# A change to a kernel

A Trainium2 kernel in raw Bass. Each change is traced through the code before it is run; then its result is given, and at the end why.

## The inputs

From the reference program:

~~~python
kernel_name = 'mk_recurrent_d1_jaxref_r4_c70a21'
~~~

The reference program's inputs, by name, type and shape:

~~~text
L0_attn_x: float32 [4, 1024, 256]
L0_attn_W_q: float32 [256, 256]
L0_attn_W_k: float32 [256, 256]
L0_attn_W_v: float32 [256, 256]
L0_attn_W_o: float32 [256, 256]
L0_ffn_wqkv: float32 [2, 256, 1536]
L0_ffn_q_scale: float32 [2, 64]
L0_ffn_k_scale: float32 [2, 64]
L0_ffn_wo: float32 [2, 512, 256]
L0_ffn_ln_g: float32 [2, 256]
L0_ffn_ln_b: float32 [2, 256]
L0_ffn_w1: float32 [2, 256, 1364]
L0_ffn_b1: float32 [2, 1364]
L0_ffn_w2: float32 [2, 682, 256]
L0_ffn_b2: float32 [2, 256]
~~~

## The kernel

This version passes the check below. Parts that the changes do not touch are left out, as marked.

~~~python
import numpy as np
import concourse.bass as bass
from concourse import mybir
from contextlib import ExitStack
F32 = mybir.dt.float32
F32R = mybir.dt.float32r
BF16 = mybir.dt.bfloat16
ALU = mybir.AluOpType
ACT = mybir.ActivationFunctionType
AX = mybir.AxisListType
P = 128
D = 256
# ... lines 13 to 16 left out
TPB = SEQ // P
SUP = 4
SUPERS = TILES // SUP
# ... lines 20 to 34 left out
HID = 682
HC = 6
QK_SCALE = 8.0
NEG = -1e30
WHOLE = HID // P
TAIL = HID - WHOLE * P
GATE_ROW = 64
TAIL_COL = 2 * WHOLE * P
ONE = 1
# ... lines 44 to 60 left out
def phase_project(nc, K, x, X, QKP, VA, wqk, wv):
    with ExitStack() as c:
# ... lines 63 to 88 left out
        mv_ready, ve_ready, rstd_ready = sem("p1_mv_ready"), sem("p1_ve_ready"), sem("p1_rstd_ready")
        xn_ready = sem("p1_xn_ready")
        xn_stored = [sem(f"p1_xn_stored{i}") for i in range(2)]
        t_ready, t_hi, t_lo = sem("p1_t_ready"), sem("p1_t_hi"), sem("p1_t_lo")
# ... lines 93 to 146 left out
        def _(pool):
            pool.sem_inc(part2, CG)
            def rstd_of(s, j):
                pool.wait_ge(mv_ready, ONE + (s + 1) * SUP)
                pool.sem_inc(K.passed, 1)
                pool.tensor_scalar(ve[:, j], mv[:, j, :, 1], 1e-5, None, ALU.add).then_inc(ve_ready, 1)
                pool.wait_ge(ve_ready, ONE + s + 1)
                pool.tensor_tensor(rstd[:, j], ve[:, j], K.mhalf[:, 0:SUP], ALU.pow).then_inc(rstd_ready, 1)
            def step(s, j, it, final):
                if not final:
                    rstd_of(s + 1, 1 - j)
                for g in range(CG):
                    pool.wait_ge(part1, ONE + s * CG + g + 1)
                    pool.tensor_tensor(parts[:, g, 2], rest[:, g], parts[:, g, 1],
                                       ALU.subtract).then_inc(part2, 1)
# ... lines 162 to 180 left out
        def _(act):
            act.wait_ge(w_loaded, ONE + 32)
            act.activation(whi[:, :, :], wst[:, :, :], ACT.Copy).then_inc(w_hi, 1)
            def hi_of(s, j):
                act.wait_ge(t_ready, ONE + s + 1)
                act.activation(thi[:, j], pT[:, :, :], ACT.Copy).then_inc(t_hi, 1)
            def step(s, j, it, final):
                for g in range(CG):
# ... lines 189 to 191 left out
                    act.activation(parts[:, g, 0], pQ[:, g], ACT.Copy).then_inc(part0, 1)
                    act.wait_ge(rest_ready, ONE + CG + u + 1)
                    act.activation(parts[:, g, 1], rest[:, g], ACT.Copy).then_inc(part1, 1)
# ... lines 195 to 198 left out
        def _(dve):
            start_at_one(dve, mine + K.stacks[3])
            dve.sem_inc(rest_ready, CG)
            dve.sem_inc(v_copied, 2)
            def moments(s, j, it):
# ... lines 204 to 207 left out
                dve.sem_inc(K.passed, 1)
                for n in range(SUP):
                    dve.bn_aggr(mv[:, j, n], stt[:, j, n]).then_inc(mv_ready, 1)
            def normalise(s, j, it):
                dve.wait_ge(xn_stored[j], ONE + it * 16)
                dve.wait_ge(rstd_ready, ONE + s + 1)
                for n in range(SUP):
                    ins = dve.tensor_scalar(xn[:, j, n], xin[:, j, n], mv[:, j, n, 0:1], rstd[:, j, n:n + 1],
                                            ALU.subtract, ALU.mult)
                ins.then_inc(xn_ready, 1)
            def lo_of(s, j):
                dve.wait_ge(t_hi, ONE + s + 1)
                dve.tensor_tensor(tlo[:, j], pT[:, :, :], thi[:, j].bitcast(F32), ALU.subtract).then_inc(t_lo, 1)
            def first():
                moments(0, 0, 0)
                normalise(0, 0, 0)
                dve.wait_ge(w_hi, ONE + 1)
                dve.tensor_tensor(wlo[:, :, :], wst[:, :, :], whi[:, :, :].bitcast(F32), ALU.subtract).then_inc(w_split, 1)
                lo_of(0, 0)
                dve.wait_ge(v_preset, ONE + 2)
            def step(s, j, it, final):
                if not final:
                    moments(s + 1, 1 - j, it + j)
                for g in range(CG):
                    if g == 1 and not final:
                        normalise(s + 1, 1 - j, it + j)
# ... lines 234 to 236 left out
                    dve.tensor_tensor(rest[:, g], pQ[:, g], parts[:, g, 0], ALU.subtract).then_inc(rest_ready, 1)
# ... lines 238 to 247 left out
        def _(pe):
            def transposes(s, j):
                pe.wait_ge(xn_ready, ONE + s + 1)
                pe.wait_ge(t_lo, ONE + s)
# ... lines 252 to 254 left out
                ins.then_inc(t_ready, 1)
# ... lines 256 to 258 left out
            def step(s, j, it, final):
                pe.wait_ge(t_lo, ONE + s + 1)
# ... lines 261 to 280 left out
def phase_causal(nc, K, QKP, VA, AO):
# ... lines 282 to 288 left out
    NEARLY = max(end for _, end in EARLY.values())
# ... lines 290 to 321 left out
    with ExitStack() as c:
# ... lines 323 to 360 left out
        def _(pool):
# ... lines 362 to 370 left out
            for s, n in K.starts:
                pool.sem_inc(s, n)
            def step(n, u, it, started, more):
                for i, k in enumerate(DIAGONAL):
                    for pair in range(2):
                        p = pr[:, k % 2, pair, :, 0:P]
                        pool.wait_ge(p_ready, ONE + 2 + n * 2 * NSTEP + 2 * k + pair + 1)
                        pool.sem_inc(K.passed, 1)
# ... lines 379 to 413 left out
        def _(pe):
# ... lines 415 to 446 left out
            def weighted(n, u, k):
# ... lines 448 to 455 left out
                last = j == (half + 1) * (TPB // 2) - 1
                for h in range(GH):
                    ins = pe.matmul(pO[h * VW:(h + 1) * VW, o:o + w], va[:, u, j, h * VW:(h + 1) * VW],
                                    pr[:, k % 2, h // 2, h % 2, 0:w], start=j == 0, stop=last)
# ... lines 460 to 506 left out
        def _(act):
# ... lines 508 to 519 left out
            def copy_out(n, half):
                act.wait_ge(pv_done, ONE + n * NSTEP + (TPB // 2, NSTEP)[half])
                act.activation(ot[:, half], pO[:, :], ACT.Copy).then_inc(ot_copied, 1)
            act.sem_inc(p_ready, 2)
# ... lines 524 to 526 left out
        def _(dve):
# ... lines 528 to 535 left out
            def split(n, jobs_before):
                dve.wait_ge(ring_free, ONE + RING + jobs_before)
                dve.tensor_tensor(nm[:, :, :], mx[:, :, :, 0], mx[:, :, :, 1], ALU.min).then_inc(min_done, 1)
                dve.wait_ge(min_done, ONE + n + 1)
                dve.tensor_copy(nms[:, :, 0], nm[:, :, :]).then_inc(hi_done, 1)
                dve.wait_ge(hi_done, ONE + n + 1)
                dve.tensor_tensor(nms[:, :, 1], nm[:, :, :], nms[:, :, 0], ALU.subtract).then_inc(split_done, 1)
# ... lines 543 to 546 left out
            def take_out(n, half, job):
# ... lines 548 to 553 left out
                dve.tensor_tensor(att[:, half], v[:, :, :, 0:CD],
                                  rec[:, half, :, :, None].broadcast_to([P, SUP, GH, CD]),
                                  ALU.mult).then_inc(ring_free, 1)
            def first():
                for idx in range(NJ):
                    take_max(idx, (idx, 0))
                split(0, NJ)
# ... lines 561 to 563 left out
            def step(n, u, it, started, more):
                at, _ = plan(started, more)
                for job, kind, which in sum(at, []):
                    if kind == "early":
                        take_max(which, (job, n))
                    elif kind == "max":
                        take_max(which, (job, n))
                        if which == NJ - 1:
                            split(n + 1, n * RJ + job + 1)
# ... lines 573 to 578 left out
            dve.sem_inc(ring_free, RING)
# ... lines 580 to 588 left out
def phase_window(nc, K, W, F, layer, X, wqkv, wo, qk_scales, w1):
    NW = TILES
# ... lines 591 to 594 left out
    S = W.sems
    g0 = layer * NW
# ... lines 597 to 602 left out
    def ahead(w, j, it, n):
        if isinstance(w, int) and w + n >= NW:
            return None
        return w + n, (j + n) % 4, it + (j + n) // 4
    with nc.Block() as block:
        @block.sync
        def _(sp):
# ... lines 610 to 621 left out
            def start_feed():
                HA = WHOLE * P
                sp.wait_ge(S["w_split"], ONE + 4 * layer + 4)
                sp.sem_inc(K.passed, 1)
                sp.wait_ge(F.sems["cleared"], ONE + 2 * layer + 1)
                sp.sem_inc(K.passed, 1)
# ... lines 628 to 635 left out
                sp.sem_inc(K.passed, 1)
                for i in range(2):
                    load_h(sp, F, layer, X, i, i)
            def step(w, j, it):
# ... lines 640 to 644 left out
                nxt = ahead(w, j, it, 4)
                if nxt:
                    load(*nxt)
# ... lines 648 to 650 left out
            sp.sem_inc(K.passed, 1)
        @block.gpsimd
        def _(pool):
            def rotated(w, j, it):
                pool.wait_ge(S["k_copied"], ONE + g0 + w + 1)
                pool.wait_ge(S["added"], ONE + g0 + w)
                t = w % TPB
                for z in range(2):
# ... lines 659 to 661 left out
                    pool.tensor_tensor(dst, src[:, :, ::-1, :], s, ALU.mult).then_inc(S["ts_ready"], 1)
            def inverse_norm(w, j, it):
                pool.wait_ge(S["ss_ready"], ONE + g0 + w + 1)
                pool.sem_inc(K.passed, 1)
# ... lines 666 to 673 left out
            def rope(nxt):
                if nxt:
                    rotated(*nxt)
                    inverse_norm(*nxt)
                    add(*nxt)
# ... lines 679 to 681 left out
            def table(t0, t1):
                pool.tensor_tensor(tab[:, t0:t1].rearrange("p t f d -> p t (f d)"),
                                   base[:, t0:t1].rearrange("p t f d -> p t (f d)"),
                                   scales[:, :, :].rearrange("p f d -> p (f d)")[:, None, :]
                                   .broadcast_to([P, t1 - t0, 4 * LD]), ALU.mult).then_inc(S["tab_ready"], 1)
# ... lines 687 to 692 left out
            pool.sem_inc(K.passed, 1)
            pool.wait_ge(S["w_split"], ONE + 4 * layer + 4)
            pool.sem_inc(K.passed, 1)
            pool.memset(qkv_st[:, :, TAIL_COL:TAIL_COL + P], 0.0).then_inc(F.sems["cleared"], 1)
            def step(w, j, it):
                nxt = ahead(w, j, it, 2)
                if nxt:
                    pool.wait_ge(S["pn_ready"], ONE + 2 * (g0 + w) + 2)
                rope(nxt)
            steps(pool, step)
        @block.scalar
        def _(act):
            act.dma_start(scales[:, :, :], qk_scales[layer][None].broadcast_to([P, 4, LD])).then_inc(S["w_loaded"], 16)
            act.dma_start(wo_st[:, :, :], wo[layer].rearrange("(k p) n -> p k n", p=P)).then_inc(S["w_loaded"], 16)
            def turned(w, j, it):
                act.wait_ge(S["t_ready"], ONE + g0 + w + 1)
                act.activation(thi[:, j % 2], pX[:, 3, 0:D].rearrange("p (k t) -> p k t", k=KD), ACT.Copy)\
                   .then_inc(S["t_hi"], 1)
            def copy_q(w, j, it):
                act.wait_ge(S["q_ready"], ONE + g0 + w + 1)
                act.activation(qk[:, j % 2, 0:INNER], pX[:, 1], ACT.Copy).then_inc(S["q_copied"], 1)
            def copy_k(w, j, it):
                act.wait_ge(S["k_ready"], ONE + g0 + w + 1)
                act.activation(qk[:, j % 2, INNER:2 * INNER], pX[:, 2], ACT.Copy).then_inc(S["k_copied"], 1)
            def exps(w, j, it, hf):
                act.wait_ge(S["max_ready"], ONE + 2 * (g0 + w) + hf + 1)
                for h in range(4 * hf, 4 * hf + 4):
                    bank, slot = score_place(h)
                    n = 2 * bank + slot
                    ins = act.activation(pe_[:, h], pS[:, bank, slot], ACT.Exp, bias=nmax[:, n:n + 1],
                                         accum_out=sums[:, h:h + 1])
                ins.then_inc(S["exp_done"], 1)
            def copy_p(w, j, it, ch):
                act.wait_ge(S["pt_ready"], ONE + 4 * (g0 + w) + ch + 1)
                act.activation(pt[:, ch], pX[:, (0, 1, 3, 0)[ch]], ACT.Copy).then_inc(S["pt_even"], 1)
            def copy_out(w, j, it):
                act.wait_ge(S["ot_ready"], ONE + g0 + w + 1)
                act.activation(oth[:, :], pX[:, 2], ACT.Copy).then_inc(S["ot_hi"], 1)
            def copy_kt(w, j, it):
                act.wait_ge(S["kt_ready"], ONE + g0 + w + 1)
                act.activation(kt[:, :, j % 2], pX[:, 1].rearrange("p (c t) -> p c t", c=4), ACT.Copy)\
                   .then_inc(S["kt_copied"], 1)
            def squares(w, j, it):
                act.wait_ge(S["k_copied"], ONE + g0 + w + 1)
                act.wait_ge(S["ss_ready"], ONE + g0 + w)
                act.activation(sq[:, :], qk[:, j % 2], ACT.Square).then_inc(S["sq_ready"], 1)
            def copy_v(w, j, it):
                act.wait_ge(S["v_ready"], ONE + g0 + w + 1)
                act.activation(v[:, j], pX[:, 3], ACT.Copy).then_inc(S["v_copied"], 1)
            def copy_qt(w, j, it):
                act.wait_ge(S["qt_ready"], ONE + g0 + w + 1)
                act.activation(qt[:, :, :], pX[:, 3].rearrange("p (c t) -> p c t", c=4), ACT.Copy)\
                   .then_inc(S["qt_copied"], 1)
            act.wait_ge(S["cleared"], ONE + 2 * layer + 2)
            turned(0, 0, 0)
            for z in range(3):
                act.wait_ge(S["qkv_loaded"][z], ONE + (layer + 1) * 16)
                act.activation(qkv_hi[:, :, z * INNER:(z + 1) * INNER], qkv_st[:, :, z * INNER:(z + 1) * INNER],
                               ACT.Copy).then_inc(S["w_hi"], 1)
                if z == 0:
                    turned(1, 1, 0)
            for w in range(2):
                copy_q(w, w, 0)
                copy_k(w, w, 0)
                copy_v(w, w, 0)
                squares(w, w, 0)
                if w == 0:
                    act.wait_ge(S["w_loaded"], ONE + (layer + 1) * 2 * 16)
                    act.activation(wo_hi[:, :, :], wo_st[:, :, :], ACT.Copy).then_inc(S["w_hi"], 1)
            copy_kt(0, 0, 0)
            copy_qt(0, 0, 0)
            turned(2, 2, 0)
# ... lines 765 to 783 stand in the diff
                    turned(*a3)
            steps(act, step)
        @block.vector
        def _(dve):
            def split(i, lo, st, hi):
                dve.wait_ge(S["w_hi"], ONE + 4 * layer + i + 1)
                dve.tensor_tensor(lo, st, hi.bitcast(F32), ALU.subtract).then_inc(S["w_split"], 1)
            def lo_of(w, j, it):
                dve.wait_ge(S["t_hi"], ONE + g0 + w + 1)
                dve.tensor_tensor(tlo[:, j % 2], pX[:, 3, 0:D].rearrange("p (k t) -> p k t", k=KD),
                                  thi[:, j % 2].bitcast(F32), ALU.subtract).then_inc(S["t_lo"], 1)
            def cosines(w, j, it):
                dve.wait_ge(S["k_copied"], ONE + g0 + w + 1)
                dve.wait_ge(S["added"], ONE + g0 + w)
                t = w % TPB
                c = tab[:, t].rearrange("p (z f) d -> p z f d", z=2)[:, :, 0][:, :, None, :].broadcast_to([P, 2, LH, LD])
                dve.tensor_tensor(tc[:, :].rearrange("p (z h d) -> p z h d", z=2, h=LH),
                                  qk[:, j % 2].rearrange("p (z h d) -> p z h d", z=2, h=LH), c, ALU.mult)\
                   .then_inc(S["tc_ready"], 1)
            def sum_squares(w, j, it):
                dve.wait_ge(S["sq_ready"], ONE + g0 + w + 1)
                dve.wait_ge(S["ssc_ready"], ONE + g0 + w)
                dve.tensor_reduce(ss[:, j % 2], sq[:, :].rearrange("p (h d) -> p h d", d=LD), AX.X, ALU.add)\
                   .then_inc(S["ss_ready"], 1)
            def unit(w, j, it):
                dve.wait_ge(S["added"], ONE + g0 + w + 1)
                dve.wait_ge(S["rs_ready"], ONE + g0 + w + 1)
                dve.tensor_tensor(qkn[:, :].rearrange("p (h d) -> p h d", d=LD),
                                  rr[:, :].rearrange("p (h d) -> p h d", d=LD),
                                  rs[:, j % 2][:, :, None].broadcast_to([P, 2 * LH, LD]), ALU.mult)\
# ... lines 814 to 819 left out
            def normalise(w, j, it, hf):
                dve.wait_ge(S["exp_done"], ONE + 2 + 2 * (g0 + w) + hf + 1)
                dve.reciprocal(rsum[:, 4 * hf:4 * hf + 4], sums[:, 4 * hf:4 * hf + 4]).then_inc(S["rsum_ready"], 1)
                dve.wait_ge(S["rsum_ready"], ONE + 2 * (g0 + w) + hf + 1)
                for h in range(4 * hf, 4 * hf + 4):
                    ins = dve.tensor_scalar(pn[:, h], pe_[:, h], rsum[:, h:h + 1], None, ALU.mult)
                ins.then_inc(S["pn_ready"], 1)
            def copy_p(w, j, it, ch):
                dve.wait_ge(S["pt_ready"], ONE + 4 * (g0 + w) + ch + 1)
                dve.tensor_copy(pt[:, ch], pX[:, (0, 1, 3, 0)[ch]]).then_inc(S["pt_odd"], 1)
            def lo_out(w, j, it):
                dve.wait_ge(S["ot_hi"], ONE + g0 + w + 1)
                dve.tensor_tensor(otl[:, :], pX[:, 2], oth[:, :].bitcast(F32), ALU.subtract).then_inc(S["ot_lo"], 1)
            def residual(w, j, it):
                dve.wait_ge(S["wo_ready"], ONE + g0 + w + 1)
                dve.wait_ge(S["x1_stored"][j % 2], ONE + (layer * (NW // 2) + (w // 2)) * 16)
                dve.tensor_tensor(x1[:, j % 2], pX[:, 0, 0:D], xt[:, j], ALU.add).then_inc(S["x1_ready"], 1)
            lo_of(0, 0, 0)
            for z in range(3):
                cols = slice(z * INNER, (z + 1) * INNER)
                split(z, qkv_lo[:, :, cols], qkv_st[:, :, cols], qkv_hi[:, :, cols])
                if z == 0:
                    lo_of(1, 1, 0)
            dve.wait_ge(S["tab_ready"], ONE + 2 * layer + 1)
            for w in range(2):
                cosines(w, w, 0)
                sum_squares(w, w, 0)
                if w == 0:
                    split(3, wo_lo[:, :, :], wo_st[:, :, :], wo_hi[:, :, :])
                if w == 0:
                    unit(0, 0, 0)
            maxima(0, 0, 0, 0)
            lo_of(2, 2, 0)
            dve.wait_ge(S["tab_ready"], ONE + 2 * layer + 2)
            maxima(0, 0, 0, 1)
# ... lines 855 to 876 stand in the diff
            def turn_h(w, j, it):
                pe.wait_ge(S["x_loaded"][j], ONE + (layer * (NW // 4) + it + 1) * 32)
                pe.wait_ge(S["qt_copied"], ONE + g0 + w)
                pe.wait_ge(S["t_lo"], ONE + g0 + w)
                pe.transpose(pX[:, 3, 0:P], xt[:, j, 0:P], K.ident[:, :])
                pe.transpose(pX[:, 3, P:D], hs[:, j], K.ident[:, :]).then_inc(S["t_ready"], 1)
            def project(w, j, it):
                pe.wait_ge(S["t_lo"], ONE + g0 + w + 1)
                for z in range(3):
                    if z == 0:
                        pe.wait_ge(S["kt_copied"], ONE + g0 + w)
                        pe.wait_ge(S["q_copied"], ONE + g0 + w)
                    elif z == 1:
                        pe.wait_ge(S["ot_lo"], ONE + g0 + w)
                        pe.wait_ge(S["k_copied"], ONE + g0 + w)
                    else:
                        pe.wait_ge(S["qt_copied"], ONE + g0 + w)
                        pe.wait_ge(S["v_copied"], ONE + g0 + w)
                        if isinstance(w, int) and w == 0:
                            pe.wait_ge(S["t_lo"], ONE + g0 + 2)
# ... lines 897 to 909 left out
                        ins = pe.transpose(pX[:, bank, o:o + P], pn[:, 2 * ch + hh, s * P:(s + 1) * P], K.ident[:, :])
                ins.then_inc(S["pt_ready"], 1)
            def values(w, j, it, ch):
                if ch % 2 == 0:
                    pe.wait_ge(S["pt_even"], ONE + 2 * (g0 + w) + ch // 2 + 1)
                else:
                    pe.wait_ge(S["pt_odd"], ONE + 2 * (g0 + w) + ch // 2 + 1)
                for s in range(2):
                    vj = j if s == j % 2 else (j - 1) % 4
                    for hh in range(2):
                        h, o = 2 * ch + hh, (2 * hh + s) * P
                        ins = pe.matmul(pX[hh * LD:(hh + 1) * LD, 2, ch * P:(ch + 1) * P], v[:, vj, h * LD:(h + 1) * LD],
                                        pt[:, ch, o:o + P], start=s == 0, stop=s == 1)
                if ch == 3:
# ... lines 924 to 948 stand in the diff
                pe.wait_ge(S["q_copied"], ONE + g0 + last)
                for ch in range(4):
                    ins = pe.transpose(pX[:, 1, ch * P:(ch + 1) * P], qkn[:, INNER + ch * P:INNER + (ch + 1) * P],
                                       K.ident[:, :])
                ins.then_inc(S["kt_ready"], 1)
            def turn_q(w, j, it):
                last = min(w + 2, NW) if isinstance(w, int) else w + 2
                pe.wait_ge(S["v_copied"], ONE + g0 + last)
                for ch in range(4):
                    ins = pe.transpose(pX[:, 3, ch * P:(ch + 1) * P], qkn[:, ch * P:(ch + 1) * P], K.ident[:, :])
                ins.then_inc(S["qt_ready"], 1)
            def output(w, j, it):
                pe.wait_ge(S["ot_hi"], ONE + g0 + w + 1)
                terms = [(oth, m, k) for k in range(KI) for m in (wo_hi, wo_lo)] + [(otl, wo_hi, k) for k in range(KI)]
                for i, (t, m, k) in enumerate(terms):
                    if i == 2 * KI:
                        pe.wait_ge(S["ot_lo"], ONE + 2 + g0 + w + 1)
                    ins = pe.matmul(pX[:, 0, 0:D], t[:, k * P:(k + 1) * P], m[:, k], start=i == 0,
                                    stop=i == len(terms) - 1)
                ins.then_inc(S["wo_ready"], 1)
            def mask(w, j, it):
                kind = it % 2 if j == 0 else (2 if j % 2 else 1)
                for b in range(4):
                    pe.wait_ge(S["exp_done"], ONE + 2 * (g0 + w) + b // 2 + 1)
                    pe.matmul(pS[:, b].rearrange("p h k -> p (h k)"), K.identb[:, :], masks[:, kind], start=True,
                              stop=False)
            def score(w, j, it, hf):
                if hf == 0:
                    pe.wait_ge(S["kt_copied"], ONE + 1 + g0 + w + 1)
                    pe.wait_ge(S["qt_copied"], ONE + 1 + g0 + w + 1)
# ... lines 979 to 986 left out
                turn_h(w, w, 0)
            for w in range(2):
                project(w, w, 0)
            pe.wait_ge(S["cleared"], ONE + 2 * layer + 2)
            pe.wait_ge(S["w_split"], ONE + 4 * layer + 4)
            turn_k(0, 0, 0)
            turn_q(0, 0, 0)
            mask(0, 0, 0)
            score(0, 0, 0, 0)
            turn_h(2, 2, 0)
            score(0, 0, 0, 1)
            def step(w, j, it):
                a1, a2, a3 = (ahead(w, j, it, n) for n in (1, 2, 3))
# ... lines 1000 to 1013 stand in the diff
    N = SUP * P
    HA = WHOLE * P
    (w2_st, w2_hi, w2_lo, b1a, b1g, lng, lnb, b2t, hh, xr, stt, mv, ve, rstd, hn, hf, thi, tlo, gl, af,
     ahi, alo, xb, x2, pT, pH, pO) = F.tensors
    w1_st, w1_hi, w1_lo = W.weights
    S = F.sems
    g0 = layer * NS
    def steps(e, step):
        with e.Fori(0, NS // 2 - 2) as it:
            step(it * 2 + 1, 1, it)
            step(it * 2 + 2, 0, it + 1)
        step(NS - 3, 1, NS // 2 - 2)
        step(NS - 2, 0, NS // 2 - 1)
# ... lines 1027 to 1030 left out
    def chunks_of(w, part):
        if part == 2:
            return w[:, :, TAIL_COL:TAIL_COL + P]
        half = slice(3 * P * part, (3, WHOLE)[part] * P)
        return w[:, :, 0:TAIL_COL].rearrange("p k (z c) -> p k z c", z=2)[:, :, :, half]
    with nc.Block() as block:
        @block.sync
        def _(sp):
# ... lines 1039 to 1045 left out
            for half, bias in ((0, b1a), (1, b1g)):
                first = half * HID
                load(bias[:, 0:WHOLE], b1[layer][first:first + HA].rearrange("(c p) -> p c", p=P), True)
                load(bias[GATE_ROW:GATE_ROW + TAIL, WHOLE:HC],
                     b1[layer][first + HA:first + HID].rearrange("(p c) -> p c", c=1), True)
            sp.wait_ge(S["cleared"], ONE + 2 * layer + 2)
            sp.sem_inc(K.passed, 1)
            load(w2_st[:, 0:WHOLE], w2[layer][0:HA].rearrange("(c p) n -> p c n", p=P))
            for row0 in (0, GATE_ROW):
                load(w2_st[row0:row0 + TAIL, WHOLE], w2[layer][HA:HID])
# ... lines 1056 to 1058 left out
            def store(s, j):
                sp.wait_ge(S["x2_ready"], ONE + 2 + SUP * (g0 + s + 1))
# ... lines 1061 to 1075 left out
            for j in range(2):
                sp.wait_ge(S["x2_stored"][j], ONE + (layer + 1) * (NS // 2) * 16)
            sp.sem_inc(K.passed, 1)
        @block.gpsimd
        def _(pool):
            pool.memset(w2_st[:, HC - 1], 0.0).then_inc(S["cleared"], 1)
            def rstd_of(s, j):
                pool.wait_ge(S["mv_ready"], ONE + (g0 + s + 1) * SUP)
                pool.sem_inc(K.passed, 1)
                pool.tensor_scalar(ve[:, j], mv[:, j, :, 1], 1e-5, None, ALU.add).then_inc(S["ve_ready"], 1)
                pool.wait_ge(S["ve_ready"], ONE + g0 + s + 1)
                pool.tensor_tensor(rstd[:, j], ve[:, j], K.mhalf[:, 0:SUP], ALU.pow).then_inc(S["rstd_ready"], 1)
            def add_b2(s, j, it):
                pool.wait_ge(S["x_loaded"][j], ONE + (layer * (NS // 2) + it + 1) * 16)
# ... lines 1090 to 1109 stand in the diff
            def step(s, j, it):
                if within(s, 0) is not None:
                    body(s, j, it)
            def whole(s, j, it):
                add_b2(s - 1, 1 - j, it - 1 + j)
                step(s, j, it)
            steps(pool, whole)
        @block.scalar
        def _(act):
            act.wait_ge(S["w1_loaded"], ONE + (layer + 1) * 4 * 16)
            for part in range(3):
                act.activation(chunks_of(w1_hi, part), chunks_of(w1_st, part), ACT.Copy).then_inc(S["w_hi"], 1)
            def turned(s, j):
                act.wait_ge(S["t_ready"], ONE + g0 + s + 1)
                act.wait_ge(S["t_lo"], ONE + g0 + s)
                for k in range(KD):
                    ins = act.activation(hf[:, k], pT[:, k], ACT.Identity, bias=lnb[:, k:k + 1], scale=lng[:, k:k + 1])
                    ins.then_inc(S["hf_ready"], 1)
                act.wait_ge(S["hf_ready"], ONE + KD * (g0 + s + 1))
                act.activation(thi[:, j], hf[:, :, :], ACT.Copy).then_inc(S["t_hi"], 1)
            def gelus(s, j, midway=lambda: None):
                for ch in range(HC):
                    if ch == HC // 2:
                        midway()
                    u = (g0 + s) * HC + ch
                    act.wait_ge(S["g_ready"], ONE + u + 1)
                    act.wait_ge(S["act_ready"], ONE + u + 1)
# ... lines 1137 to 1142 stand in the diff
            act.activation(w2_hi[:, :, :], w2_st[:, :, :], ACT.Copy).then_inc(S["w_hi"], 1)
            gelus(0, 0, lambda: turned(1, 1))
            def step(s, j, it):
                if within(s, 1) is not None:
                    turned(s + 1, 1 - j)
                if within(s, 0) is not None:
                    gelus(s, j)
            steps(act, step)
        @block.vector
        def _(dve):
            def moments(s, j, it):
                dve.wait_ge(S["h_loaded"][j], ONE + (layer * (NS // 2) + it + 1) * 32)
                for n in range(SUP):
                    dve.bn_stats(stt[:, j, n], hh[:, j, n]).then_inc(S["stats"], 1)
                dve.wait_ge(S["stats"], ONE + (g0 + s) * SUP + SUP)
                dve.sem_inc(K.passed, 1)
                for n in range(SUP):
                    dve.bn_aggr(mv[:, j, n], stt[:, j, n]).then_inc(S["mv_ready"], 1)
            def normalise(s, j, it):
                dve.wait_ge(S["rstd_ready"], ONE + g0 + s + 1)
                for n in range(SUP):
                    ins = dve.tensor_scalar(hn[:, j, n], hh[:, j, n], mv[:, j, n, 0:1], rstd[:, j, n:n + 1],
                                            ALU.subtract, ALU.mult)
                ins.then_inc(S["hn_ready"], 1)
            def lo_of(s, j):
                dve.wait_ge(S["t_hi"], ONE + g0 + s + 1)
                dve.tensor_tensor(tlo[:, j], hf[:, :, :], thi[:, j].bitcast(F32), ALU.subtract).then_inc(S["t_lo"], 1)
            def gated(s, j, ch):
                u = (g0 + s) * HC + ch
                dve.wait_ge(S["gelu_done"], ONE + u + 1)
                dve.wait_ge(S["a_lo"], ONE + u)
                if ch < WHOLE:
                    dve.scalar_tensor_tensor(af[:, ch % 2], pH[:, ch % 2, 0], b1a[:, ch:ch + 1], gl[:, ch % 2],
                                             ALU.add, ALU.mult).then_inc(S["act_ready"], 1)
                else:
                    rows = slice(GATE_ROW, GATE_ROW + TAIL)
                    for row0 in (0, GATE_ROW):
                        ins = dve.scalar_tensor_tensor(af[row0:row0 + TAIL, ch % 2], pH[0:TAIL, ch % 2, 1],
                                                       b1a[rows, ch:ch + 1], gl[rows, ch % 2], ALU.add, ALU.mult)
                    ins.then_inc(S["act_ready"], 1)
            def tail_low(s, j):
                u = (g0 + s) * HC + WHOLE
                rows = slice(GATE_ROW, GATE_ROW + TAIL)
                dve.wait_ge(S["a_hi"], ONE + u + 1)
                dve.tensor_tensor(ahi[rows, j, WHOLE], af[rows, WHOLE % 2], ahi[rows, j, WHOLE].bitcast(F32),
                                  ALU.subtract).then_inc(S["a_lo"], 1)
            def residual(s, j, it):
                dve.wait_ge(S["xb_ready"], ONE + g0 + s + 1)
                dve.wait_ge(S["x2_stored"][j], ONE + (layer * (NS // 2) + it) * 16)
                for n in range(SUP):
                    if n == SUP - 1 and within(s, 1) is not None:
                        tail_low(s + 1, 1 - j)
                    dve.wait_ge(S["o_ready"], ONE + (g0 + s) * SUP + n + 1)
                    dve.tensor_tensor(x2[:, j, n], pO[:, n % 2, 0:D], xb[:, j, n], ALU.add).then_inc(S["x2_ready"], 1)
            def body(s, j, it):
                for ch in range(HC):
                    gated(s, j, ch)
                    if within(s, 2) is not None:
                        if ch == 2:
                            moments(s + 2, j, it + 1)
                        elif ch == 3:
                            normalise(s + 2, j, it + 1)
            moments(0, 0, 0)
            normalise(0, 0, 0)
            for part in range(3):
                dve.wait_ge(S["w_hi"], ONE + 4 * layer + part + 1)
                dve.tensor_tensor(chunks_of(w1_lo, part), chunks_of(w1_st, part), chunks_of(w1_hi, part).bitcast(F32),
                                  ALU.subtract).then_inc(S["w_split"], 1)
# ... lines 1211 to 1214 left out
            normalise(1, 1, 0)
            gated(0, 0, 1)
            dve.wait_ge(S["w_hi"], ONE + 4 * layer + 4)
            dve.tensor_tensor(w2_lo[:, :, :], w2_st[:, :, :], w2_hi[:, :, :].bitcast(F32), ALU.subtract)\
               .then_inc(S["w_split"], 1)
            for ch in range(2, HC):
# ... lines 1221 to 1223 left out
                elif ch == HC // 2:
                    lo_of(1, 1)
                    normalise(2, 0, 1)
            tail_low(0, 0)
            def step(s, j, it):
# ... lines 1229 to 1232 left out
                residual(s - 1, 1 - j, it - 1 + j)
            steps(dve, step)
        @block.tensor
        def _(pe):
            def turn(s, j):
                pe.wait_ge(S["hn_ready"], ONE + g0 + s + 1)
                pe.wait_ge(S["hf_ready"], ONE + KD * (g0 + s))
# ... lines 1240 to 1242 left out
                ins.then_inc(S["t_ready"], 1)
            def up(s, j, midway=lambda: None):
                pe.wait_ge(S["t_lo"], ONE + g0 + s + 1)
                for ch in range(HC):
                    if ch == HC // 2:
                        midway()
                    u = (g0 + s) * HC + ch
                    pe.wait_ge(S["act_ready"], ONE + u + 1)
                    for half in range(2) if ch < WHOLE else (1,):
                        col = half * HA + ch * P if ch < WHOLE else TAIL_COL
                        cols = slice(col, col + P)
                        terms = [(m, t, k) for k in range(KD) for m, t in ((w1_hi, thi), (w1_hi, tlo), (w1_lo, thi))]
                        for i, (m, t, k) in enumerate(terms):
                            ins = pe.matmul(pH[:, ch % 2, half], m[:, k, cols], t[:, j, k], start=i == 0,
                                            stop=i == len(terms) - 1)
                    ins.then_inc(S["g_ready"], 1)
            def down(s, j):
                for n in range(SUP):
                    pe.wait_ge(S["a_lo"], ONE + 1 + (g0 + s) * HC + HC)
                    pe.wait_ge(S["x2_ready"], ONE + (g0 + s) * SUP + n + 1)
                    ts = slice(n * P, (n + 1) * P)
                    terms = [(t, m, ch) for ch in range(WHOLE) for t, m in ((ahi, w2_hi), (ahi, w2_lo), (alo, w2_hi))]
                    terms += [(ahi, w2_hi, WHOLE), (ahi, w2_lo, WHOLE)]
                    for i, (t, m, ch) in enumerate(terms):
                        ins = pe.matmul(pO[:, n % 2, 0:D], t[:, j, ch, ts], m[:, ch], start=i == 0,
                                        stop=i == len(terms) - 1)
                    ins.then_inc(S["o_ready"], 1)
            turn(0, 0)
            pe.wait_ge(S["w_split"], ONE + 4 * layer + 1)
            def midway():
                pe.wait_ge(S["w_split"], ONE + 4 * layer + 3)
                turn(1, 1)
            up(0, 0, midway)
            pe.wait_ge(S["w_split"], ONE + 4 * layer + 4)
            pe.sem_inc(K.passed, 1)
# ... lines 1278 to 1284 left out
def phase_output(nc, K, AO, X, x, wo, out):
    with ExitStack() as c:
# ... lines 1287 to 1310 left out
        t_ready, t_hi, t_lo = sem("p3_t_ready"), sem("p3_t_hi"), sem("p3_t_lo")
# ... lines 1312 to 1322 left out
        def _(sp):
# ... lines 1324 to 1337 left out
            def step(s, j, it, more):
                ahead = not (isinstance(s, int) and s + 2 >= SUPERS)
                if ahead:
                    sp.wait_ge(t_ready, ONE + s + 1)
# ... lines 1342 to 1346 left out
                if ahead:
# ... lines 1348 to 1352 left out
        def _(act):
            act.wait_ge(w_loaded, ONE + 16)
            act.activation(whi[:, :, :], wst[:, :, :], ACT.Copy).then_inc(w_hi, 1)
            def hi_of(s, j):
                act.wait_ge(t_ready, ONE + s + 1)
                act.activation(thi[:, j], pT[:, :, :], ACT.Copy).then_inc(t_hi, 1)
# ... lines 1359 to 1367 left out
        def _(dve):
            start_at_one(dve, mine)
            dve.wait_ge(w_hi, ONE + 1)
            dve.tensor_tensor(wlo[:, :, :], wst[:, :, :], whi[:, :, :].bitcast(F32), ALU.subtract).then_inc(w_split, 1)
            def lo_of(s, j):
                dve.wait_ge(t_hi, ONE + s + 1)
                dve.tensor_tensor(tlo[:, j], pT[:, :, :], thi[:, j].bitcast(F32), ALU.subtract).then_inc(t_lo, 1)
            lo_of(0, 0)
            dve.sem_inc(prod_ready, 2)
            def step(s, j, it, more):
# ... lines 1378 to 1380 left out
                for v in range(2):
                    dve.wait_ge(o_ready, ONE + 2 * s + v + 1)
                    dve.tensor_tensor(prod[:, j, 2 * v:2 * v + 2], pO[:, v], gate[:, j, 2 * v:2 * v + 2],
                                      ALU.mult).then_inc(prod_ready, 1)
# ... lines 1385 to 1390 left out
        def _(pe):
            def turn(s, j, it):
                pe.wait_ge(a_loaded[j], ONE + (it + 1) * 16)
                pe.wait_ge(t_lo, ONE + s)
# ... lines 1395 to 1397 left out
                ins.then_inc(t_ready, 1)
            turn(0, 0, 0)
            pe.wait_ge(w_split, ONE + 1)
            def step(s, j, it, more):
                pe.wait_ge(t_lo, ONE + s + 1)
# ... lines 1403 to 1419 left out
def start_at_one(e, sems):
    for s in sems:
        for x in (s if isinstance(s, list) else [s]):
            e.sem_inc(x, ONE)
# ... lines 1424 to 1442 left out
def feed_tensors(nc, c, F):
# ... lines 1444 to 1446 left out
    F.tensors = (
        sb("w2_st", [P, HC, D], F32), sb("w2_hi", [P, HC, D], F32R), sb("w2_lo", [P, HC, D], F32R),
        sb("b1a", [P, HC], F32), sb("b1g", [P, HC], F32), sb("lng", [P, KD], F32), sb("lnb", [P, KD], F32),
# ... lines 1450 to 1453 left out
        sb("af", [P, 2, N], F32), sb("ahi", [P, 2, HC, N], F32R), sb("alo", [P, 2, HC, N], F32R),
        sb("xb", [P, 2, SUP, D], F32), sb("x2", [P, 2, SUP, D], F32),
        ps("pT", [P, KD, N], F32), ps("pH", [P, 2, 2, N], F32), ps("pO", [P, 2, 512], F32))
def program(nc, x, wqk, wv, woc, wqkv, wo, qk_scales, ln_g, ln_b, w1, b1, w2, b2, tables, out):
    with ExitStack() as c:
# ... lines 1459 to 1463 left out
        K = Named()
        K.passed = c.enter_context(nc.semaphore("passed"))
        K.ident = sb("ident", [P, P], F32)
        K.identb = sb("identb", [P, P], BF16)
        K.mhalf = sb("mhalf", [P, 2 * LH], F32)
        K.zeros = sb("zeros", [(2 * LAYERS + 1) * BATCH, D], F32)
        K.masks = sb("masks", [P, 3, 4 * P], BF16)
        K.base = sb("base", [P, TPB, 4, LD], F32)
        WS = semaphores(c, nc, "w_", (
            "w_loaded", "w_hi", "w_split", "cleared", "tab_ready", "x1_ready", "ss_ready", "k_copied", "sq_ready",
            "added", "ts_ready", "ssc_ready", "rs_ready", "rsum_ready", "pn_ready", "t_ready", "t_hi", "t_lo",
            "q_ready", "k_ready", "v_ready", "q_copied", "v_copied", "max_ready", "exp_done", "pt_ready",
            "pt_even", "pt_odd", "kt_ready", "kt_copied", "qt_ready", "qt_copied", "ot_ready", "ot_hi", "ot_lo",
            "tc_ready", "qkn_ready", "s_ready", "wo_ready"), {"qkv_loaded": 3, "x_loaded": 4, "x1_stored": 2})
        FS = semaphores(c, nc, "f_", (
            "w_loaded", "w1_loaded", "ln_loaded", "w_hi", "w_split", "cleared", "x2_ready", "hn_ready", "xb_ready", "mv_ready", "ve_ready",
            "rstd_ready", "act_ready", "a_hi", "a_lo", "t_ready", "t_hi", "t_lo", "hf_ready", "g_ready",
            "gelu_done", "stats", "o_ready"), {"h_loaded": 2, "x_loaded": 2, "x2_stored": 2})
        K.starts = [(x, ONE) for sems in (WS, FS) for v in sems.values() for x in (v if isinstance(v, list) else [v])]
        K.starts += [(WS["kt_copied"], 1), (WS["exp_done"], 2), (WS["x1_ready"], 2), (WS["ot_lo"], 2),
                     (WS["qt_copied"], 1), (FS["act_ready"], 2), (FS["x2_ready"], 2), (FS["a_lo"], 1)]
        made = c.enter_context(nc.semaphore("made"))
        K.zeroed = zeroed = c.enter_context(nc.semaphore("zeroed"))
        with nc.Block() as block:
            @block.gpsimd
            def _(pool):
                pool.memset(K.mhalf[:, :], -0.5)
                pool.memset(K.zeros[:, :], 0.0).then_inc(made, 1)
                pool.wait_ge(made, 1)
                pool.memset(K.ident[:, :], 0.0).then_inc(made, 1)
                pool.memset(K.identb[:, :], 0.0).then_inc(made, 1)
                pool.wait_ge(made, 3)
                for t in (K.ident, K.identb):
                    pool.affine_select(out=t[:, :], in_=t[:, :], compare_op=ALU.not_equal, fill=1.0,
                                       base=0, pattern=[[-1, P]], channel_multiplier=1).then_inc(made, 1)
            @block.sync
            def _(sp):
# ... lines 1501 to 1503 left out
        with ExitStack() as c1:
            K.stacks = (c1.enter_context(nc.sbuf_tensor("ca_qs", [SROWS, SLOTS, GH, SEQ], BF16)),
                        c1.enter_context(nc.sbuf_tensor("ca_ks", [SROWS, SLOTS, GH, SEQ], BF16)),
                        c1.enter_context(nc.sbuf_tensor("ca_va", [P, SLOTS, TPB, GH * VW], F32)),
                        [c1.enter_context(nc.semaphore(f"ca_loaded{i}")) for i in range(SLOTS)])
            phase_project(nc, K, x, X, QKP, VA, wqk, wv)
            phase_causal(nc, K, QKP, VA, AO)
        with ExitStack() as c2:
            sb2 = lambda n, s, d: c2.enter_context(nc.sbuf_tensor(n, s, d))
            weights = (sb2("big_st", [P, KD, 2 * HC * P], F32), sb2("big_hi", [P, KD, 2 * HC * P], F32R),
                       sb2("big_lo", [P, KD, 2 * HC * P], F32R))
            W, F = Named(), Named()
            W.weights, W.sems, F.sems = weights, WS, FS
# ... lines 1517 to 1561 left out
~~~

## The check

Each version is built for the chip and then run in the instruction-level simulator with its race detector on. The run must end, and the outputs must be finite and agree with the reference within bounds. A version can fail by a data race, a semaphore race, a deadlock, NaN or inf, wrong values, a read of memory that it has not written, or a refusal by the build. The simulator fills memory that was never written with NaN and refuses most reads of bytes that still belong to an earlier tile.

## Change 1, to the kernel above

~~~diff
--- before.py
+++ after.py
@@ -765,19 +765,19 @@
             def step(w, j, it):
                 a1, a2, a3 = (ahead(w, j, it, n) for n in (1, 2, 3))
                 exps(w, j, it, 0)
+                exps(w, j, it, 1)
                 if a2:
                     copy_q(*a2)
-                exps(w, j, it, 1)
-                if a2:
                     copy_k(*a2)
                 copy_p(w, j, it, 0)
                 if a2:
                     copy_v(*a2)
                 copy_p(w, j, it, 2)
+                if a1:
+                    copy_kt(*a1)
                 if a2:
                     squares(*a2)
                 if a1:
-                    copy_kt(*a1)
                     copy_qt(*a1)
                 copy_out(w, j, it)
                 if a3:
@@ -855,22 +855,21 @@
             def step(w, j, it):
                 a1, a2, a3 = (ahead(w, j, it, n) for n in (1, 2, 3))
                 normalise(w, j, it, 0)
+                normalise(w, j, it, 1)
                 if a1:
                     unit(*a1)
-                normalise(w, j, it, 1)
                 copy_p(w, j, it, 1)
-                if a2:
-                    sum_squares(*a2)
                 copy_p(w, j, it, 3)
                 if a2:
                     cosines(*a2)
+                    sum_squares(*a2)
                 lo_out(w, j, it)
                 if a3:
                     lo_of(*a3)
-                residual(w, j, it)
                 if a1:
                     maxima(*a1, 0)
                     maxima(*a1, 1)
+                residual(w, j, it)
             steps(dve, step)
         @block.tensor
         def _(pe):
@@ -924,25 +923,28 @@
                     ins.then_inc(S["ot_ready"], 1)
             def attend(w, j, it):
                 last = min(w + 3, NW) if isinstance(w, int) else w + 3
+                nxt = ahead(w, j, it, 1)
                 pe.wait_ge(S["x1_ready"], ONE + 2 + g0 + w)
                 turn_p(w, j, it, 0, 0)
                 pe.wait_ge(S["q_copied"], ONE + g0 + last)
                 pe.wait_ge(S["kt_copied"], ONE + 1 + g0 + w + 1)
                 turn_p(w, j, it, 1, 1)
-                pe.wait_ge(S["k_copied"], ONE + g0 + last)
-                pe.wait_ge(S["ot_lo"], ONE + 2 + g0 + w)
-                values(w, j, it, 0)
+                if nxt:
+                    mask(*nxt)
                 pe.wait_ge(S["v_copied"], ONE + g0 + last)
                 pe.wait_ge(S["qt_copied"], ONE + 1 + g0 + w + 1)
                 turn_p(w, j, it, 2, 3)
-                values(w, j, it, 1)
+                pe.wait_ge(S["pt_even"], ONE + 2 * (g0 + w) + 1)
                 turn_p(w, j, it, 3, 0)
-                values(w, j, it, 2)
-                nxt = ahead(w, j, it, 1)
                 if nxt:
+                    pe.wait_ge(S["pt_odd"], ONE + 2 * (g0 + w) + 1)
                     turn_k(*nxt)
+                    pe.wait_ge(S["pt_even"], ONE + 2 * (g0 + w) + 2)
                     turn_q(*nxt)
-                values(w, j, it, 3)
+                pe.wait_ge(S["k_copied"], ONE + g0 + last)
+                pe.wait_ge(S["ot_lo"], ONE + 2 + g0 + w)
+                for ch in range(4):
+                    values(w, j, it, ch)
             def turn_k(w, j, it):
                 last = min(w + 2, NW) if isinstance(w, int) else w + 2
                 pe.wait_ge(S["qkn_ready"], ONE + g0 + w + 1)
@@ -1000,14 +1002,12 @@
                 if a2:
                     project(*a2)
                 attend(w, j, it)
-                if a1:
-                    mask(*a1)
                 if a3:
                     turn_h(*a3)
-                output(w, j, it)
                 if a1:
                     score(*a1, 0)
                     score(*a1, 1)
+                output(w, j, it)
             steps(pe, step)
 def phase_feed(nc, K, W, F, layer, X, ln_g, ln_b, b1, w2, b2):
     NS = SUPERS
@@ -1090,20 +1090,16 @@
                 pool.wait_ge(S["x2_ready"], ONE + 2 + SUP * (g0 + s))
                 pool.tensor_tensor(xb[:, j], xr[:, j], b2t[:, None, :].broadcast_to([P, SUP, D]), ALU.add)\
                     .then_inc(S["xb_ready"], 1)
-            def split(s, j, ch):
+            def low(s, j, ch):
                 u = (g0 + s) * HC + ch
-                pool.wait_ge(S["act_ready"], ONE + 2 + u + 1)
-                pool.sem_inc(K.passed, 1)
-                pool.tensor_scalar(ahi[:, j, ch], af[:, ch % 2], 1.0, None, ALU.mult).then_inc(S["a_hi"], 1)
-                if ch < WHOLE:
-                    pool.wait_ge(S["a_hi"], ONE + u + 1)
-                    pool.tensor_tensor(alo[:, j, ch], af[:, ch % 2], ahi[:, j, ch].bitcast(F32), ALU.subtract)\
-                        .then_inc(S["a_lo"], 1)
+                pool.wait_ge(S["a_hi"], ONE + u + 1)
+                pool.tensor_tensor(alo[:, j, ch], af[:, ch % 2], ahi[:, j, ch].bitcast(F32), ALU.subtract)\
+                    .then_inc(S["a_lo"], 1)
             rstd_of(0, 0)
             rstd_of(1, 1)
             def body(s, j, it):
-                for ch in range(HC):
-                    split(s, j, ch)
+                for ch in range(WHOLE):
+                    low(s, j, ch)
                     if ch == 1 and within(s, 2) is not None:
                         rstd_of(s + 2, j)
             body(0, 0, 0)
@@ -1137,6 +1133,8 @@
                     rows = slice(0, P) if ch < WHOLE else slice(GATE_ROW, GATE_ROW + TAIL)
                     act.activation(gl[rows, ch % 2], pH[rows, ch % 2, 1], ACT.Gelu, bias=b1g[rows, ch:ch + 1])\
                        .then_inc(S["gelu_done"], 1)
+                    act.wait_ge(S["act_ready"], ONE + 2 + u + 1)
+                    act.activation(ahi[:, j, ch], af[:, ch % 2], ACT.Copy).then_inc(S["a_hi"], 1)
             act.wait_ge(S["ln_loaded"], ONE + (layer + 1) * 2 * 16)
             turned(0, 0)
             act.wait_ge(S["w_loaded"], ONE + (layer + 1) * 8 * 16)
~~~

### Trace

1. Hunks in order.
 - Window ACT `step`: `exps(.,1)` precedes `copy_q`, and `copy_kt` precedes `squares`. Touches pS, qk, kt, pX bank 1 and sq, among others.
 - Window DVE `step`: `normalise(.,1)` precedes `unit`, `cosines` precedes `sum_squares`, and `residual` follows `maxima`. Touches pn, qkn, rr, tc, ss, x1.
 - PE `attend`: `mask(w+1)` moves inside, all `values` go last, and three explicit waits on pt_even/pt_odd appear.
 - PE `step`: `mask` leaves, and `output` follows `score`.
 - Feed Pool: `split` becomes `low`, which makes only alo for ch 0 to 4.
 - Feed ACT `gelus`: after each Gelu, a wait on act_ready and a Copy into ahi with a_hi.

2. pX banks in `attend(w)`. Bank 0: `x1_ready >= ONE+2+g0+w`, preset ONE+2, means residual(w-1) is done, so turn_p 0 may write. turn_p 3 reuses bank 0 after `pt_even >= ONE+2*(g0+w)+1`, which is ch 0 copied. At w=0, layer 0 that is 2, the first copy. Bank 1: turn_p 1 waits q_copied for w+2 and kt_copied for w. Then `pt_odd >= ONE+2*(g0+w)+1` means ch 1 is copied before turn_k. Bank 3: turn_p 2 waits v_copied(w+2) and qt_copied(w), and `pt_even ... +2` precedes turn_q. Each wait formerly supplied by `values` has its replacement.

3. Bank 2: `values` now start after k_copied for `last` and ot_lo with real count w. For w=0 the preset 2 covers the latter. Near the end `last = min(w+3, NW)` caps the count, as project stops there. Output writes bank 0 after `values` ch 3 waited pt_odd 2w+2, so ch 3 has left bank 0. These close.

4. Does the early mask overwrite live scores? `mask(w+1)` waits `exp_done >= ONE+2*(g0+w+1)+b//2+1`. With preset 2, the real count is 2w+1 for banks 0-1 and 2w+2 for banks 2-3, which are exps(w,0) and exps(w,1). The open groups lie in pS and everything between goes to pX, so their written bits are not cleared by another start: the Trainium skill's PSUM page limits that clearing to the written bank. The `a1` arguments and `nxt` are the same call.

5. Deadlock walk for a middle window w.
 - ACT: exps 0 and 1 need maxima(w), done in the last DVE step. copy_q, copy_k and copy_v need project(w+2), whose waits are kt(w), qt(w), lo_out(w-1), lo_of(w+2) and copy_q, copy_k and copy_v of w+1, all of step w-1. copy_p 0 then frees turn_p 3.
 - DVE: normalise 0 and 1, then unit(w+1), which needs Pool's rope(w+1) from the previous step. copy_p 1 and copy_p 3 follow.
 - PE reaches turn_k and turn_q, so ACT does copy_kt, squares (ss_ready of w+1 exists) and copy_qt.
 - DVE cosines needs added(w+1), then sum_squares needs that squares. PE values release copy_out, then lo_out.
 - turn_h(w+3) waits qt_copied real w+2 and t_lo real w+3, both available. Then score, output, maxima, residual. No engine waits on a later item of another. At the last windows the `if` arms drop in matching pairs.

6. Does `pn_ready` still protect Pool's overwrites? Pool waits `pn_ready >= ONE+2*(g0+w)+2` before rope(w+2). Formerly that implied unit(w+1), the reader of rr, was done; now normalise(w,1) precedes unit(w+1). The body of `add` is left out, but it consumes tc of w+2, whose tc_ready comes from cosines(w+2), after unit(w+1) on DVE in both orders. The prelude has the same shape: unit(0) precedes cosines(1) with no pn_ready before it. rs is indexed `j % 2`, so rope(w+2) writes the slot of w, read by unit(w) a step earlier. The exact destination of `rotated` is left out; ts_ready and its added wait point to a buffer apart from rr. No printed line shows a race.

7. Other window buffers. qkn is written by unit(w+1) after normalise(w,1), hence after score(w), which follows turn_k(w) and turn_q(w). qk slot j%2 is written by copy_q(w+2) after exps(w), which depends on unit(w) and so on added(w). pn for w is written only after exp_done(w), which follows score(w) and all turn_p(w-1). pt[:, ch] is rewritten after turn_p(w), queued behind values(w-1); TensorE completes matmuls in program order by the skill's TensorE page. v slot (j+2)%4 held w-2, last read by values(w-1), before project(w+2). tc waits added and sq waits ss_ready.

8. Feed: ACT's wait on `act_ready >= ONE+2+u+1` after Gelu u. With preset ONE+2 it is met by gated(u), which needs gelu_done(u+1) already posted by the preceding activation, and `a_lo >= ONE+u`. a_lo has preset 1, so real u-1. For u=2 this is low(0), needing a_hi 1, posted before Gelu 1. For u=7, tail_low(0) is required and stands before gated(1,.) in DVE order. There is no cycle. Prologue: ACT writes w2_hi before gelus(0), so DVE's wait after gated(0,0,1) is met. `midway` turned(1) comes after chunks 0-2, and PE turn(1) also stands before chunk 3.

9. Who frees ahi[:, j] for reuse? Formerly Pool's add_b2(s-1) waited x2_ready after residual(s-2). ACT has no such wait. Yet it waits act_ready from gated(s,ch), behind residual(s-2) on DVE, and that residual waited o_ready for every n of down(s-2). For s=2, residual(0) ends DVE step 1. The order holds transitively.

10. af reuse: gated(u) needs unit u-2's a_lo, and low or tail_low waits its a_hi, so both readers are finished. Pool's dropped act_ready wait is covered by a_hi, since ACT waited act_ready. Could low(s+1,0) fill in for tail_low(s) in a_lo? It now needs gated(s+1,0), behind tail_low(s), so no. Chunk 5 copies all rows; rows outside the two tail blocks hold chunk 3's finite values against zeroed w2 rows. The ACT Copy into F32R is the form thi already uses, SBUF to SBUF.

11. Forecast: nothing found fails on the printed lines. The riskiest access is Pool's rr write against unit(w+1), closed by tc_ready from cosines(w+2) behind it; the second is ACT's ahi write, closed by act_ready behind residual(s-2). The version is expected to pass, with the left-out `rotated` and `add` lines as the remaining risk.

Verdict before the run: it passes the check (chance of passing: 77 in 100).

### Result

The version failed with a semaphore race.

~~~text
SemaphoreRace: DVE (I-11038) waits for semaphore $163 f_a_lo >= 7, which can be met by Pool (I-10189) (incremented it to 7) and also by DVE (I-11010) (incremented it to 8): on hardware the wait may pass after either.
~~~

## Trying a fix

DVE's wait for `f_a_lo >= 7` is `ONE + u` in `gated(1, 0)` of layer 0, with u = 6. The semaphore starts at `ONE` plus the preset 1, so 2; `low(0, 0)` to `low(0, 4)` on Pool bring it to 7, and `tail_low(0, 0)` on DVE (I-11010) to 8. Formerly Pool made `a_hi` for chunk 5 after its `a_lo` for chunk 4, so `tail_low` came last. The change lets ACT make it: that copy needs `gated(0, 5)`, which proves only `low(0, 3)`. `tail_low` may then stand in for `low(0, 4)`, which still reads `af[:, 0]`. The repair here puts `tail_low` behind chunk 4. A wait for `ONE + 1 + u`, u = 5 here, does so in the prologue and in every `residual`, and keeps ACT's copies. The other printed `a_lo` waits rely on this same order.

~~~diff
--- before.py
+++ after.py
@@ -1183,4 +1183,5 @@
                 rows = slice(GATE_ROW, GATE_ROW + TAIL)
                 dve.wait_ge(S["a_hi"], ONE + u + 1)
+                dve.wait_ge(S["a_lo"], ONE + 1 + u)
                 dve.tensor_tensor(ahi[rows, j, WHOLE], af[rows, WHOLE % 2], ahi[rows, j, WHOLE].bitcast(F32),
                                   ALU.subtract).then_inc(S["a_lo"], 1)
~~~

The new wait asks for 7 at super 0: the preset and all five lows. The increment to 8 then follows the increment to 7, and `low(1, 0)` already follows `tail_low` through `gated(1, 0)`. No cycle appears: `low(s, 4)` needs ACT's chunk 4 copy, the earlier lows and moments, all issued before `tail_low`. What remains is a second fault that this one hid, most likely around the left-out `rotated` and `add` lines. Chance of passing: 84 in 100.

The patched version passed the check.

The run confirms that the added wait orders the two producers without a deadlock; the patched version was not run on a chip. It cures the fault and gives up only the overlap of `tail_low` with `low(s, ., 4)`, an order the passing kernel had. By the printed lines, making `gated` at chunk 0 wait for one more would also serve; that was not run.

"in every `residual`" holds only where `within(s, 1)` does. "The other printed `a_lo` waits rely on this same order" is false: `down` and `gated` at chunk 1 count all six.

## Why change 1 failed

The deciding rule for a wait for at least a count: an increment that it did not count, and that could otherwise stand in for a counted one, is safe only when it is ordered after the wait, or after the increments that the wait counted. DVE's own increment from `tail_low` comes before the wait in `gated` at chunk 0, so it needed the second order.

Before the change, Pool's queue gave that order: the chunk 5 `ahi` copy stood behind the chunk 4 `alo`, and `tail_low` waited for the copy's `a_hi`.

A run of the failing version on a chip could give wrong values, by the code: the next super's `gated` at chunk 0 writes `af[:, 0]` while `low` for chunk 4 may still read it. How often Pool would be that late is not run.

The trace in hindsight. Step 10 went wrong. It says "`gated(u)` needs unit u-2's a_lo, and low or tail_low waits its a_hi, so both readers are finished", taking a count as proof of which instruction had incremented. It then tested only whether `low(s+1,0)` could stand in for `tail_low(s)`, never whether `tail_low(s)` could stand in for `low(s,4)`.

Step 8 had the arithmetic at hand: the real count is u-1, so u = 6 needs five increments, while six can come from units 0 to 5 on two engines. It tried u = 2 and u = 7 and skipped 6. Step 11 inherits the miss: it forecasts a pass and sees the remaining risk in the left-out `rotated` and `add` lines, while the race lies in printed lines.

The diff showed the lost order: the removed Pool `ahi` copy carried `.then_inc(S["a_hi"], 1)`, and the new ACT copy carries it behind `act_ready`. Step 10's line that the dropped `act_ready` wait is covered by `a_hi` is sound for Pool's reads, but says nothing about `tail_low`.

To carry over. When a change moves an increment to another engine, list every semaphore whose increments come from more than one engine and were ordered through it, and for each wait ask which increments could make up the count in any order, especially at the boundary between two producers.
